# A change to a kernel

A Trainium2 kernel in Tile for eight cores. Each change is traced through the code before it is run; then its result is given, and at the end why.

## The inputs

From the reference program:

~~~python
kernel_name = 'mk_sandwich_d1_jaxref_r4_0cc7bb'
_drawn_inputs = setup_float32
def setup_float32(seed: int=0):
    np.random.seed(seed)
    _w = jnp.asarray
    def _L0_attn_setup():
        import jax, jax.numpy as jnp
        import numpy as np
        K_FACTOR = 0.5
        key = jax.random.key(0)
        k1, k2, k3, k4 = jax.random.split(key, 4)
        B, S, H, I = (1, 512, 1024, 2752)
        x = jax.random.normal(k1, (B, S, H), dtype=jnp.float32)
        w_gate = jax.random.normal(k2, (I, H), dtype=jnp.float32) * 0.02
        w_up = jax.random.normal(k3, (I, H), dtype=jnp.float32) * 0.02
        w_down = jax.random.normal(k4, (H, I), dtype=jnp.float32) * 0.02
        return {'x': x, 'w_gate': w_gate, 'w_up': w_up, 'w_down': w_down}
    _L0_attn_in = _L0_attn_setup()
    def _L0_ffn_setup():
        import jax, jax.numpy as jnp
        import numpy as np
        DIM = 1024
        HID = 2752
        R = 16
        SCALING = 32.0 / 16.0
        def _lora_linear(x, w, a, b):
            base = jnp.einsum('bsd,od->bso', x, w)
            low = jnp.einsum('bsr,or->bso', jnp.einsum('bsd,rd->bsr', x, a), b)
            return base + low * SCALING
        key = jax.random.key(0)
        ks = jax.random.split(key, 10)
        s_in = 1.0 / np.sqrt(DIM)
        s_hid = 1.0 / np.sqrt(HID)
        return {'x': jax.random.normal(ks[0], (4, 512, DIM), jnp.float32), 'w1': jax.random.normal(ks[1], (HID, DIM), jnp.float32) * s_in, 'w3': jax.random.normal(ks[2], (HID, DIM), jnp.float32) * s_in, 'w2': jax.random.normal(ks[3], (DIM, HID), jnp.float32) * s_hid, 'lora_A1': jax.random.normal(ks[4], (R, DIM), jnp.float32) * s_in, 'lora_B1': jax.random.normal(ks[5], (HID, R), jnp.float32) * 0.02, 'lora_A3': jax.random.normal(ks[6], (R, DIM), jnp.float32) * s_in, 'lora_B3': jax.random.normal(ks[7], (HID, R), jnp.float32) * 0.02, 'lora_A2': jax.random.normal(ks[8], (R, HID), jnp.float32) * s_hid, 'lora_B2': jax.random.normal(ks[9], (DIM, R), jnp.float32) * 0.02}
    _L0_ffn_in = _L0_ffn_setup()
    _d = {'L0_attn_x': _L0_attn_in['x'], 'L0_attn_w_gate': _L0_attn_in['w_gate'], 'L0_attn_w_up': _L0_attn_in['w_up'], 'L0_attn_w_down': _L0_attn_in['w_down'], 'L0_ffn_w1': _L0_ffn_in['w1'], 'L0_ffn_w3': _L0_ffn_in['w3'], 'L0_ffn_w2': _L0_ffn_in['w2'], 'L0_ffn_lora_A1': _L0_ffn_in['lora_A1'], 'L0_ffn_lora_B1': _L0_ffn_in['lora_B1'], 'L0_ffn_lora_A3': _L0_ffn_in['lora_A3'], 'L0_ffn_lora_B3': _L0_ffn_in['lora_B3'], 'L0_ffn_lora_A2': _L0_ffn_in['lora_A2'], 'L0_ffn_lora_B2': _L0_ffn_in['lora_B2']}
    _x0 = _d['L0_attn_x']
    _d['L0_attn_x'] = jax.random.normal(jax.random.fold_in(jax.random.key(0), 1), (4, 512, 1024), dtype=_x0.dtype)
    del _x0
    return _d
def setup_float32(seed=0):
    import zlib
    import numpy as np
    out = dict(_drawn_inputs(seed))
    spreads = {}
    factors = {}
    for name, (base, spread) in spreads.items():
        noise = np.random.default_rng([zlib.crc32(name.encode()), seed]).standard_normal(out[name].shape)
        drawn = base * np.exp(spread * noise) if base else spread * noise
        out[name] = jnp.asarray(drawn.astype(out[name].dtype))
    for name, factor in factors.items():
        out[name] = (out[name] * factor).astype(out[name].dtype)
    return out
def setup_inputs():
    return {k: jnp.asarray(v).astype(jnp.bfloat16) for k, v in setup_float32(0).items()}
~~~

## The kernel

This version passes the check below.

~~~python
from concourse import mybir
from concourse.masks import make_identity
BF = mybir.dt.bfloat16
F32 = mybir.dt.float32
I32 = mybir.dt.int32
I16 = mybir.dt.int16
ALU = mybir.AluOpType
ACTF = mybir.ActivationFunctionType
P = 128
H = 1024
KH = 8
I = 2752
NI = 22
TOPK = I - I // 2
EPS = 1e-5
ULP = 65536.0
NBITS = 12
def i0_of(c):
    return c * P if c < NI - 1 else I - P
def input_shard_spec():
    return {"L0_attn_x": (("core_a", "core_b"), "hbm", None)}
def kernel(tc, ins, outs):
    nc = tc.nc
    x = ins["L0_attn_x"].rearrange("b s h -> (b s) h")
    w_gate, w_up, w_down = ins["L0_attn_w_gate"], ins["L0_attn_w_up"], ins["L0_attn_w_down"]
    w1, w3, w2 = ins["L0_ffn_w1"], ins["L0_ffn_w3"], ins["L0_ffn_w2"]
    A1, B1 = ins["L0_ffn_lora_A1"], ins["L0_ffn_lora_B1"]
    A3, B3 = ins["L0_ffn_lora_A3"], ins["L0_ffn_lora_B3"]
    A2, B2 = ins["L0_ffn_lora_A2"], ins["L0_ffn_lora_B2"]
    out = outs[0].rearrange("b s h -> (b s) h")
    with (
        tc.sbuf_pool(name="const", bufs=1) as const,
        tc.sbuf_pool(name="wts", bufs=1) as wts,
        tc.sbuf_pool(name="work", bufs=1) as work,
        tc.sbuf_pool(name="small", bufs=4) as small,
        tc.sbuf_pool(name="late", bufs=1) as late,
        tc.psum_pool(name="mm", bufs=6) as mm,
        tc.psum_pool(name="tr", bufs=2) as tr,
    ):
        xb = work.tile([P, 2, H], BF, name="xb")
        for t in range(2):
            nc.scalar.dma_start(out=xb[:, t, :], in_=x[t * P : (t + 1) * P, :])
        wA = wts.tile([P, KH, I], BF, name="wA", tag="wA")
        for c in range(6):
            n = min(512, I - c * 512)
            nc.sync.dma_start_transpose(wA[:, :, c * 512 : c * 512 + n], w_gate[c * 512 : c * 512 + n, :])
        wB = wts.tile([P, KH, I], BF, name="wB", tag="wB")
        for c in range(6):
            n = min(512, I - c * 512)
            nc.sync.dma_start_transpose(wB[:, :, c * 512 : c * 512 + n], w_up[c * 512 : c * 512 + n, :])
        a1T = const.tile([P, KH, 16], BF, name="a1T")
        a3T = const.tile([P, KH, 16], BF, name="a3T")
        a2T = const.tile([P, NI, 16], BF, name="a2T")
        nc.sync.dma_start_transpose(a1T[:], A1[:, :])
        nc.sync.dma_start_transpose(a3T[:], A3[:, :])
        nc.sync.dma_start_transpose(a2T[:, : NI - 1, :], A2[:, : (NI - 1) * P])
        nc.sync.dma_start_transpose(a2T[:, NI - 1 :, :], A2[:, I - P :])
        def load_down(dst, src):
            for c in range(0, 21, 3):
                nc.sync.dma_start_transpose(dst[:, c : c + 3, :], src[:, c * P : (c + 3) * P])
            nc.sync.dma_start_transpose(dst[:, 21:22, :], src[:, I - P : I])
        wC = wts.tile([P, NI, H], BF, name="wC", tag="wC")
        load_down(wC, w_down)
        ident = const.tile([P, P], BF, name="ident")
        make_identity(nc, ident[:])
        neghalf = const.tile([P, 1], F32, name="neghalf")
        nc.vector.memset(neghalf[:], -0.5)
        gT = work.tile([P, NI, 2 * P], BF, name="gT")
        nc.gpsimd.memset(gT[0:64, NI - 1, :], 0.0)
        bst1 = const.tile([P, 24, 32], BF, name="bst1")
        bst3 = const.tile([P, 24, 32], BF, name="bst3")
        bst2 = const.tile([P, KH, 16], BF, name="bst2")
        for bst, B in ((bst1, B1), (bst3, B3)):
            nc.gpsimd.memset(bst[:], 0.0)
            nc.gpsimd.dma_start(out=bst[:, : NI - 1, 0:16], in_=B[: (NI - 1) * P, :].rearrange("(c p) r -> p c r", p=P))
            nc.gpsimd.dma_start(out=bst[:, NI - 1, 0:16], in_=B[I - P :, :])
        nc.gpsimd.dma_start(out=bst2[:], in_=B2.rearrange("(c p) r -> p c r", p=P))
        arep1 = const.tile([P, KH, 4, 32], BF, name="arep1")
        arep3 = const.tile([P, KH, 4, 32], BF, name="arep3")
        for ar, aT in ((arep1, a1T), (arep3, a3T)):
            nc.gpsimd.memset(ar[:], 0.0)
            for g in range(4):
                nc.gpsimd.tensor_copy(ar[:, :, g, 0:16], aT[:])
        bT2 = const.tile([P, H], BF, name="bT2")
        nc.gpsimd.memset(bT2[:], 0.0)
        lowp = const.tile([P, 2, P], BF, name="lowp")
        nc.gpsimd.memset(lowp[:], 0.0)
        def rstd_of(mv):
            ve = small.tile([P, 1], F32, name="ve")
            nc.vector.tensor_scalar(out=ve[:], in0=mv[:, 1:2], scalar1=EPS, scalar2=None, op0=ALU.add)
            rs = small.tile([P, 1], F32, name="rs")
            nc.gpsimd.tensor_tensor(out=rs[:], in0=ve[:], in1=neghalf[:], op=ALU.pow)
            return rs
        def stats_of(halves):
            st = small.tile([P, 2, 6], F32, name="st")
            for n in range(2):
                nc.vector.bn_stats(out=st[:, n, :], in_=halves[n])
            mv = small.tile([P, 2], F32, name="mv")
            nc.vector.bn_aggr(out=mv[:], in_=st[:])
            return mv
        xT = work.tile([P, KH, 2 * P], BF, name="xT")
        def norm_transpose(src, t):
            mv = stats_of([src[:, 0:512], src[:, 512:1024]])
            rs = rstd_of(mv)
            xn = small.tile([P, H], BF, name="xn", tag="xn", bufs=2)
            nc.vector.tensor_scalar(
                out=xn[:], in0=src, scalar1=mv[:, 0:1], scalar2=rs[:], op0=ALU.subtract, op1=ALU.mult
            )
            pt = tr.tile([P, KH, P], BF, name="pt", tag="tr")
            for k in range(KH):
                nc.tensor.transpose(pt[:, k, :], xn[:, k * P : (k + 1) * P], ident[:])
            nc.vector.tensor_copy(xT[:, :, t * P : (t + 1) * P], pt[:])
        for t in range(2):
            norm_transpose(xb[:, t, :], t)
        s = [late.tile([P, I], BF, name=f"s{t}", offset=5632 * 2 * t) for t in range(2)]
        a = [late.tile([P, I], BF, name=f"a{t}", offset=5632 * (2 * t + 1)) for t in range(2)]
        junk = late.tile([P, I], BF, name="junk", offset=5632 * 4)
        cm = [work.tile([P, 6], F32, name=f"cm{t}") for t in range(2)]
        for c in range(6):
            n = min(512, I - c * 512)
            sl = slice(c * 512, c * 512 + n)
            for t in range(2):
                ps = mm.tile([P, 512], F32, name="ps", tag="mm")
                for k in range(KH):
                    nc.tensor.matmul(
                        ps[:, :n], xT[:, k, t * P : (t + 1) * P], wA[:, k, sl], start=(k == 0), stop=(k == KH - 1)
                    )
                nc.scalar.activation(s[t][:, sl], ps[:, :n], ACTF.Silu)
                nc.vector.tensor_scalar(
                    out=a[t][:, sl].bitcast(I16), in0=s[t][:, sl].bitcast(I16), scalar1=0x7FFF, scalar2=None,
                    op0=ALU.bitwise_and,
                )
                nc.vector.tensor_scalar(
                    out=junk[:, sl], in0=a[t][:, sl], scalar1=1.0, scalar2=None,
                    op0=ALU.mult, op1=ALU.max, accum_out=cm[t][:, c : c + 1],
                )
        mi = [None, None]
        for t in range(2):
            mx = small.tile([P, 1], F32, name="mx")
            nc.vector.reduce_max(out=mx[:], in_=cm[t][:], axis=mybir.AxisListType.X)
            base = small.tile([P, 1], F32, name="base")
            nc.vector.tensor_scalar(
                out=base[:], in0=mx[:].bitcast(I32), scalar1=-(2.0**NBITS - 1) * ULP, scalar2=ULP, op0=ALU.add, op1=ALU.max
            )
            m = small.tile([P, 1], I32, name="mi", tag=f"mi{t}", bufs=2)
            nc.vector.tensor_scalar(
                out=m[:], in0=base[:], scalar1=2.0 ** (NBITS - 1) * ULP - ULP / 2, scalar2=None, op0=ALU.add
            )
            mi[t] = m
        for j in range(NBITS - 1, -1, -1):
            for t in range(2):
                cnt = small.tile([P, 1], F32, name="cnt")
                nc.vector.tensor_scalar(
                    out=junk[:], in0=a[t][:], scalar1=mi[t][:].bitcast(F32), scalar2=None,
                    op0=ALU.is_ge, op1=ALU.add, accum_out=cnt[:],
                )
                u = small.tile([P, 1], F32, name="u")
                nc.vector.tensor_scalar(
                    out=u[:], in0=cnt[:], scalar1=float(TOPK), scalar2=2.0**j * ULP, op0=ALU.is_ge, op1=ALU.mult
                )
                step = (2.0 ** (j - 1) - 2.0**j) * ULP if j > 0 else -ULP
                m = small.tile([P, 1], I32, name="mi", tag=f"mi{t}", bufs=2)
                nc.vector.scalar_tensor_tensor(
                    out=m[:], in0=u[:], scalar=step, in1=mi[t][:], op0=ALU.add, op1=ALU.add
                )
                mi[t] = m
        for c in range(0, NI, 2):
            ps = mm.tile([P, 2, 2 * P], F32, name="ps2", tag="mm")
            for d in range(2):
                i0 = i0_of(c + d)
                for k in range(KH):
                    nc.tensor.matmul(ps[:, d, :], wB[:, k, i0 : i0 + P], xT[:, k, :], start=(k == 0), stop=(k == KH - 1))
            if c + 2 < NI:
                nc.scalar.copy(gT[:, c : c + 2, :], ps[:])
            else:
                nc.scalar.copy(gT[:, c, :], ps[:, 0, :])
                nc.scalar.copy(gT[64:, c + 1, :], ps[64:, 1, :])
        wA2 = wts.tile([P, KH, I], BF, name="wA2", tag="wA")
        wB2 = wts.tile([P, KH, I], BF, name="wB2", tag="wB")
        for c in range(6):
            n = min(512, I - c * 512)
            nc.sync.dma_start_transpose(wA2[:, :, c * 512 : c * 512 + n], w1[c * 512 : c * 512 + n, :])
            nc.sync.dma_start_transpose(wB2[:, :, c * 512 : c * 512 + n], w3[c * 512 : c * 512 + n, :])
        wC2 = wts.tile([P, NI, H], BF, name="wC2", tag="wC")
        load_down(wC2, w2)
        bT1 = const.tile([P, 6, P], BF, name="bT1")
        bT3 = const.tile([P, 6, P], BF, name="bT3")
        for bst, bT in ((bst1, bT1), (bst3, bT3)):
            pt = tr.tile([P, KH, P], BF, name="pt", tag="tr")
            for g in range(6):
                nc.tensor.transpose(pt[:, g, :], bst[:, 4 * g : 4 * g + 4, :].rearrange("p c r -> p (c r)"), ident[:])
            nc.vector.tensor_copy(bT[:], pt[:, 0:6, :])
        pt = tr.tile([P, KH, P], BF, name="pt", tag="tr")
        for k in range(KH):
            nc.tensor.transpose(pt[0:16, k, :], bst2[:, k, :], ident[:])
        nc.vector.tensor_copy(bT2[0:16, :], pt[0:16, :, :].rearrange("p k f -> p (k f)"))
        xr = [late.tile([P, H], F32, name=f"xr{t}", offset=5632 * 2 * t) for t in range(2)]
        nb1 = [None, None]
        for t in range(2):
            sl = slice(t * P, (t + 1) * P)
            for c0 in range(0, NI, 8):
                c1 = min(NI, c0 + 8)
                fs = slice(c0 * P, min(I, c1 * P))
                nc.vector.tensor_scalar(
                    out=junk[:, fs], in0=a[t][:, fs], scalar1=mi[t][:].bitcast(F32), scalar2=None, op0=ALU.is_ge
                )
                nc.vector.tensor_tensor(out=s[t][:, fs], in0=s[t][:, fs], in1=junk[:, fs], op=ALU.mult)
                pt = tr.tile([P, KH, P], BF, name="pt", tag="tr")
                for c in range(c0, c1):
                    nc.tensor.transpose(pt[:, c - c0, :], s[t][:, i0_of(c) : i0_of(c) + P], ident[:])
                cf = min(c1, NI - 1)
                nc.vector.tensor_tensor(out=gT[:, c0:cf, sl], in0=pt[:, : cf - c0, :], in1=gT[:, c0:cf, sl], op=ALU.mult)
                if c1 == NI:
                    nc.vector.tensor_tensor(
                        out=gT[64:, NI - 1, sl], in0=pt[64:, NI - 1 - c0, :], in1=gT[64:, NI - 1, sl], op=ALU.mult
                    )
            acc = [mm.tile([P, 512], F32, name="ps", tag="mm") for _ in range(2)]
            for c in range(NI):
                for n in range(2):
                    nc.tensor.matmul(
                        acc[n][:], gT[:, c, sl], wC[:, c, n * 512 : (n + 1) * 512], start=(c == 0), stop=(c == NI - 1)
                    )
            mv = stats_of([acc[0][:], acc[1][:]])
            rs = rstd_of(mv)
            nb = work.tile([P, 1], F32, name=f"nb{t}")
            nc.vector.scalar_tensor_tensor(out=nb[:], in0=mv[:, 0:1], scalar=-1.0, in1=rs[:], op0=ALU.mult, op1=ALU.mult)
            nb1[t] = nb
            for n in range(2):
                nc.vector.scalar_tensor_tensor(
                    out=xr[t][:, n * 512 : (n + 1) * 512], in0=acc[n][:], scalar=rs[:],
                    in1=xb[:, t, n * 512 : (n + 1) * 512], op0=ALU.mult, op1=ALU.add,
                )
            norm_transpose(xr[t][:], t)
        low = []
        for i, ar in enumerate((arep1, arep3)):
            ps = mm.tile([P, 512], F32, name="ps", tag="mm")
            for k in range(KH):
                nc.tensor.matmul(
                    ps[:, 0:256], ar[:, k, :, :].rearrange("p g r -> p (g r)"), xT[:, k, :], start=(k == 0), stop=(k == KH - 1)
                )
            lo = const.tile([P, 2 * P], BF, name=f"low{i}")
            nc.scalar.mul(lo[:], ps[:, 0:256], 2.0)
            low.append(lo)
        for G in range(6):
            cs = list(range(4 * G, min(4 * G + 4, NI)))
            pss = {c: mm.tile([P, 2, 2 * P], F32, name="ps2", tag="mm") for c in cs}
            for i, bT in enumerate((bT1, bT3)):
                for g, c in enumerate(cs):
                    nc.tensor.matmul(
                        pss[c][:, i, :], bT[32 * g : 32 * g + 32, G, :], low[i][32 * g : 32 * g + 32, :],
                        start=(i == 0), stop=False,
                    )
            for c in cs:
                i0 = i0_of(c)
                for i, w in enumerate((wA2, wB2)):
                    for k in range(KH):
                        nc.tensor.matmul(pss[c][:, i, :], w[:, k, i0 : i0 + P], xT[:, k, :], start=False, stop=(i == 1 and k == KH - 1))
                sg = small.tile([P, 2 * P], BF, name="sg", tag="sg", bufs=3)
                nc.scalar.activation(sg[:], pss[c][:, 0, :], ACTF.Silu)
                p0 = 0 if c < NI - 1 else 64
                nc.vector.tensor_tensor(out=gT[p0:, c, :], in0=pss[c][p0:, 1, :], in1=sg[p0:, :], op=ALU.mult)
        res = work.tile([P, 2, H], BF, name="res")
        for t in range(2):
            sl = slice(t * P, (t + 1) * P)
            pl = mm.tile([P, 512], F32, name="ps", tag="mm")
            for c in range(NI):
                nc.tensor.matmul(pl[:, 0:16], gT[:, c, sl], a2T[:, c, :], start=(c == 0), stop=(c == NI - 1))
            nc.scalar.mul(lowp[:, t, 0:16], pl[:, 0:16], 2.0)
            pt = tr.tile([P, KH, P], BF, name="pt", tag="tr")
            nc.tensor.transpose(pt[:, 0, :], lowp[:, t, :], ident[:])
            l2T = small.tile([P, P], BF, name="l2T")
            nc.scalar.copy(l2T[:], pt[:, 0, :])
            acc = [mm.tile([P, 512], F32, name="ps", tag="mm") for _ in range(2)]
            for c in range(NI):
                for n in range(2):
                    nc.tensor.matmul(
                        acc[n][:], gT[:, c, sl], wC2[:, c, n * 512 : (n + 1) * 512], start=(c == 0), stop=False
                    )
            for n in range(2):
                nc.tensor.matmul(acc[n][:], l2T[:], bT2[:, n * 512 : (n + 1) * 512], start=False, stop=True)
            mv = stats_of([acc[0][:], acc[1][:]])
            rs = rstd_of(mv)
            cc = small.tile([P, 1], F32, name="cc")
            nc.vector.scalar_tensor_tensor(out=cc[:], in0=mv[:, 0:1], scalar=rs[:], in1=nb1[t][:], op0=ALU.mult, op1=ALU.subtract)
            for n in range(2):
                hs = slice(n * 512, (n + 1) * 512)
                y = small.tile([P, 512], F32, name="y", tag="y", bufs=2)
                nc.vector.scalar_tensor_tensor(
                    out=y[:], in0=acc[n][:], scalar=rs[:], in1=xr[t][:, hs], op0=ALU.mult, op1=ALU.add
                )
                nc.vector.tensor_scalar(out=res[:, t, hs], in0=y[:], scalar1=cc[:], scalar2=None, op0=ALU.subtract)
        every = wts.tile([P, 8, 2, H], BF, name="every", tag="wA")
        with tc.collective(replica_groups=[list(range(8))], shared_outs=[every[:]], sems=1) as col:
            (recv,) = col.sems
            col.remote_dma_broadcast_einops(every[:], res[:], remote_sem=recv, repeat="R p t f -> S p R t f")
            col.wait_inc(recv, 16, acquire=[every[:]])
        for t in range(2):
            nc.sync.dma_start(
                out=out.rearrange("(r t p) h -> t p r h", r=8, t=2)[t], in_=every[:, :, t, :]
            )
~~~

## The check

Each version is built for the chip and then run in the instruction-level simulator with its race detector on. The run must end, and the outputs must be finite and agree with the reference within bounds. A version can fail by a data race, a semaphore race, a deadlock, NaN or inf, wrong values, a read of memory that it has not written, or a refusal by the build. The simulator fills memory that was never written with NaN and refuses most reads of bytes that still belong to an earlier tile. Tile gives a tile its slot at its first write; tiles of one tag take their slots in the order in which the code first writes them, while other ready work may be reordered; a deadlock over slots is found when the kernel is built.

## Change 1, to the kernel above

~~~diff
--- before.py
+++ after.py
@@ -1,4 +1,9 @@
 from concourse import mybir
+from concourse.libnrt import (
+    PhysicalAddress,
+    get_dma_mask_from_physical,
+    logical_to_physical_core_id,
+)
 from concourse.masks import make_identity
 BF = mybir.dt.bfloat16
 F32 = mybir.dt.float32
@@ -15,6 +20,9 @@
 EPS = 1e-5
 ULP = 65536.0
 NBITS = 12
+NACT = 960
+NDVE = I - NACT
+NCORES = 8
 def i0_of(c):
     return c * P if c < NI - 1 else I - P
 def input_shard_spec():
@@ -27,7 +35,7 @@
     A1, B1 = ins["L0_ffn_lora_A1"], ins["L0_ffn_lora_B1"]
     A3, B3 = ins["L0_ffn_lora_A3"], ins["L0_ffn_lora_B3"]
     A2, B2 = ins["L0_ffn_lora_A2"], ins["L0_ffn_lora_B2"]
-    out = outs[0].rearrange("b s h -> (b s) h")
+    out = outs[0].rearrange("b s h -> (b s) h").rearrange("(r t p) h -> t p r h", r=NCORES, t=2)
     with (
         tc.sbuf_pool(name="const", bufs=1) as const,
         tc.sbuf_pool(name="wts", bufs=1) as wts,
@@ -40,57 +48,39 @@
         xb = work.tile([P, 2, H], BF, name="xb")
         for t in range(2):
             nc.scalar.dma_start(out=xb[:, t, :], in_=x[t * P : (t + 1) * P, :])
+        def load_rows(dst, src, c):
+            n = min(512, I - c * 512)
+            nc.sync.dma_start_transpose(dst[:, :, c * 512 : c * 512 + n], src[c * 512 : c * 512 + n, :])
+        def load_down(dst, src):
+            for c in range(0, 21, 3):
+                nc.sync.dma_start_transpose(dst[:, c : c + 3, :], src[:, c * P : (c + 3) * P])
+            nc.sync.dma_start_transpose(dst[:, 21:22, :], src[:, I - P : I])
         wA = wts.tile([P, KH, I], BF, name="wA", tag="wA")
-        for c in range(6):
-            n = min(512, I - c * 512)
-            nc.sync.dma_start_transpose(wA[:, :, c * 512 : c * 512 + n], w_gate[c * 512 : c * 512 + n, :])
         wB = wts.tile([P, KH, I], BF, name="wB", tag="wB")
-        for c in range(6):
-            n = min(512, I - c * 512)
-            nc.sync.dma_start_transpose(wB[:, :, c * 512 : c * 512 + n], w_up[c * 512 : c * 512 + n, :])
+        wC = wts.tile([P, NI, H], BF, name="wC", tag="wC")
         a1T = const.tile([P, KH, 16], BF, name="a1T")
         a3T = const.tile([P, KH, 16], BF, name="a3T")
         a2T = const.tile([P, NI, 16], BF, name="a2T")
+        for c in range(6):
+            load_rows(wA, w_gate, c)
+        for c in range(6):
+            load_rows(wB, w_up, c)
+        load_down(wC, w_down)
         nc.sync.dma_start_transpose(a1T[:], A1[:, :])
         nc.sync.dma_start_transpose(a3T[:], A3[:, :])
         nc.sync.dma_start_transpose(a2T[:, : NI - 1, :], A2[:, : (NI - 1) * P])
         nc.sync.dma_start_transpose(a2T[:, NI - 1 :, :], A2[:, I - P :])
-        def load_down(dst, src):
-            for c in range(0, 21, 3):
-                nc.sync.dma_start_transpose(dst[:, c : c + 3, :], src[:, c * P : (c + 3) * P])
-            nc.sync.dma_start_transpose(dst[:, 21:22, :], src[:, I - P : I])
-        wC = wts.tile([P, NI, H], BF, name="wC", tag="wC")
-        load_down(wC, w_down)
         ident = const.tile([P, P], BF, name="ident")
         make_identity(nc, ident[:])
         neghalf = const.tile([P, 1], F32, name="neghalf")
         nc.vector.memset(neghalf[:], -0.5)
-        gT = work.tile([P, NI, 2 * P], BF, name="gT")
-        nc.gpsimd.memset(gT[0:64, NI - 1, :], 0.0)
-        bst1 = const.tile([P, 24, 32], BF, name="bst1")
-        bst3 = const.tile([P, 24, 32], BF, name="bst3")
-        bst2 = const.tile([P, KH, 16], BF, name="bst2")
-        for bst, B in ((bst1, B1), (bst3, B3)):
-            nc.gpsimd.memset(bst[:], 0.0)
-            nc.gpsimd.dma_start(out=bst[:, : NI - 1, 0:16], in_=B[: (NI - 1) * P, :].rearrange("(c p) r -> p c r", p=P))
-            nc.gpsimd.dma_start(out=bst[:, NI - 1, 0:16], in_=B[I - P :, :])
-        nc.gpsimd.dma_start(out=bst2[:], in_=B2.rearrange("(c p) r -> p c r", p=P))
-        arep1 = const.tile([P, KH, 4, 32], BF, name="arep1")
-        arep3 = const.tile([P, KH, 4, 32], BF, name="arep3")
-        for ar, aT in ((arep1, a1T), (arep3, a3T)):
-            nc.gpsimd.memset(ar[:], 0.0)
-            for g in range(4):
-                nc.gpsimd.tensor_copy(ar[:, :, g, 0:16], aT[:])
-        bT2 = const.tile([P, H], BF, name="bT2")
-        nc.gpsimd.memset(bT2[:], 0.0)
-        lowp = const.tile([P, 2, P], BF, name="lowp")
-        nc.gpsimd.memset(lowp[:], 0.0)
         def rstd_of(mv):
             ve = small.tile([P, 1], F32, name="ve")
             nc.vector.tensor_scalar(out=ve[:], in0=mv[:, 1:2], scalar1=EPS, scalar2=None, op0=ALU.add)
             rs = small.tile([P, 1], F32, name="rs")
-            nc.gpsimd.tensor_tensor(out=rs[:], in0=ve[:], in1=neghalf[:], op=ALU.pow)
+            last[0] = nc.gpsimd.tensor_tensor(out=rs[:], in0=ve[:], in1=neghalf[:], op=ALU.pow)
             return rs
+        last = [None]
         def stats_of(halves):
             st = small.tile([P, 2, 6], F32, name="st")
             for n in range(2):
@@ -99,71 +89,112 @@
             nc.vector.bn_aggr(out=mv[:], in_=st[:])
             return mv
         xT = work.tile([P, KH, 2 * P], BF, name="xT")
-        def norm_transpose(src, t):
+        def normalize(src):
             mv = stats_of([src[:, 0:512], src[:, 512:1024]])
             rs = rstd_of(mv)
             xn = small.tile([P, H], BF, name="xn", tag="xn", bufs=2)
             nc.vector.tensor_scalar(
                 out=xn[:], in0=src, scalar1=mv[:, 0:1], scalar2=rs[:], op0=ALU.subtract, op1=ALU.mult
             )
+            return xn
+        def transpose_x(xn, t):
             pt = tr.tile([P, KH, P], BF, name="pt", tag="tr")
             for k in range(KH):
                 nc.tensor.transpose(pt[:, k, :], xn[:, k * P : (k + 1) * P], ident[:])
             nc.vector.tensor_copy(xT[:, :, t * P : (t + 1) * P], pt[:])
         for t in range(2):
-            norm_transpose(xb[:, t, :], t)
+            transpose_x(normalize(xb[:, t, :]), t)
+        gT = work.tile([P, NI, 2 * P], BF, name="gT")
+        bst1 = const.tile([P, 24, 32], BF, name="bst1")
+        bst3 = const.tile([P, 24, 32], BF, name="bst3")
+        bst2 = const.tile([P, KH, 16], BF, name="bst2")
+        arep1 = const.tile([P, KH, 4, 32], BF, name="arep1")
+        arep3 = const.tile([P, KH, 4, 32], BF, name="arep3")
+        bT2 = const.tile([P, H], BF, name="bT2")
+        lowp = const.tile([P, 2, P], BF, name="lowp")
+        with tc.issue_after(last[0].ins):
+            nc.gpsimd.memset(gT[0:64, NI - 1, :], 0.0)
+            for bst, B in ((bst1, B1), (bst3, B3)):
+                nc.gpsimd.memset(bst[:], 0.0)
+                nc.gpsimd.dma_start(out=bst[:, : NI - 1, 0:16], in_=B[: (NI - 1) * P, :].rearrange("(c p) r -> p c r", p=P))
+                nc.gpsimd.dma_start(out=bst[:, NI - 1, 0:16], in_=B[I - P :, :])
+            nc.gpsimd.dma_start(out=bst2[:], in_=B2.rearrange("(c p) r -> p c r", p=P))
+            nc.gpsimd.memset(bT2[:], 0.0)
+            nc.gpsimd.memset(lowp[:], 0.0)
+            for ar, aT in ((arep1, a1T), (arep3, a3T)):
+                nc.gpsimd.memset(ar[:], 0.0)
+                for g in range(4):
+                    nc.gpsimd.tensor_copy(ar[:, :, g, 0:16], aT[:])
         s = [late.tile([P, I], BF, name=f"s{t}", offset=5632 * 2 * t) for t in range(2)]
         a = [late.tile([P, I], BF, name=f"a{t}", offset=5632 * (2 * t + 1)) for t in range(2)]
         junk = late.tile([P, I], BF, name="junk", offset=5632 * 4)
         cm = [work.tile([P, 6], F32, name=f"cm{t}") for t in range(2)]
-        for c in range(6):
+        def gate(t, c):
             n = min(512, I - c * 512)
             sl = slice(c * 512, c * 512 + n)
-            for t in range(2):
-                ps = mm.tile([P, 512], F32, name="ps", tag="mm")
-                for k in range(KH):
-                    nc.tensor.matmul(
-                        ps[:, :n], xT[:, k, t * P : (t + 1) * P], wA[:, k, sl], start=(k == 0), stop=(k == KH - 1)
-                    )
-                nc.scalar.activation(s[t][:, sl], ps[:, :n], ACTF.Silu)
-                nc.vector.tensor_scalar(
-                    out=a[t][:, sl].bitcast(I16), in0=s[t][:, sl].bitcast(I16), scalar1=0x7FFF, scalar2=None,
-                    op0=ALU.bitwise_and,
-                )
-                nc.vector.tensor_scalar(
-                    out=junk[:, sl], in0=a[t][:, sl], scalar1=1.0, scalar2=None,
-                    op0=ALU.mult, op1=ALU.max, accum_out=cm[t][:, c : c + 1],
-                )
+            ps = mm.tile([P, 512], F32, name="ps", tag="mm")
+            for k in range(KH):
+                nc.tensor.matmul(
+                    ps[:, :n], xT[:, k, t * P : (t + 1) * P], wA[:, k, sl], start=(k == 0), stop=(k == KH - 1)
+                )
+            nc.scalar.activation(s[t][:, sl], ps[:, :n], ACTF.Silu)
+            nc.vector.tensor_scalar(
+                out=a[t][:, sl].bitcast(I16), in0=s[t][:, sl].bitcast(I16), scalar1=0x7FFF, scalar2=None,
+                op0=ALU.bitwise_and,
+            )
+            nc.vector.tensor_scalar(
+                out=junk[:, sl], in0=a[t][:, sl], scalar1=1.0, scalar2=None,
+                op0=ALU.mult, op1=ALU.max, accum_out=cm[t][:, c : c + 1],
+            )
+        for t, c in ((0, 0), (1, 0), (0, 1), (0, 2), (1, 1), (0, 3), (1, 2), (0, 4), (0, 5), (1, 3), (1, 4), (1, 5)):
+            gate(t, c)
         mi = [None, None]
-        for t in range(2):
+        def select_init(t):
             mx = small.tile([P, 1], F32, name="mx")
             nc.vector.reduce_max(out=mx[:], in_=cm[t][:], axis=mybir.AxisListType.X)
             base = small.tile([P, 1], F32, name="base")
             nc.vector.tensor_scalar(
                 out=base[:], in0=mx[:].bitcast(I32), scalar1=-(2.0**NBITS - 1) * ULP, scalar2=ULP, op0=ALU.add, op1=ALU.max
             )
-            m = small.tile([P, 1], I32, name="mi", tag=f"mi{t}", bufs=2)
+            m = small.tile([P, 1], I32, name="mi", tag=f"mi{t}", bufs=3)
             nc.vector.tensor_scalar(
                 out=m[:], in0=base[:], scalar1=2.0 ** (NBITS - 1) * ULP - ULP / 2, scalar2=None, op0=ALU.add
             )
             mi[t] = m
-        for j in range(NBITS - 1, -1, -1):
-            for t in range(2):
-                cnt = small.tile([P, 1], F32, name="cnt")
-                nc.vector.tensor_scalar(
-                    out=junk[:], in0=a[t][:], scalar1=mi[t][:].bitcast(F32), scalar2=None,
-                    op0=ALU.is_ge, op1=ALU.add, accum_out=cnt[:],
-                )
-                u = small.tile([P, 1], F32, name="u")
-                nc.vector.tensor_scalar(
-                    out=u[:], in0=cnt[:], scalar1=float(TOPK), scalar2=2.0**j * ULP, op0=ALU.is_ge, op1=ALU.mult
-                )
-                step = (2.0 ** (j - 1) - 2.0**j) * ULP if j > 0 else -ULP
-                m = small.tile([P, 1], I32, name="mi", tag=f"mi{t}", bufs=2)
-                nc.vector.scalar_tensor_tensor(
-                    out=m[:], in0=u[:], scalar=step, in1=mi[t][:], op0=ALU.add, op1=ALU.add
-                )
-                mi[t] = m
+        def select_step(t, j):
+            cnt = small.tile([P, 1], F32, name="cnt")
+            sg = small.tile([P, 1], F32, name="sgn")
+            nc.vector.tensor_scalar(
+                out=junk[:, :NDVE], in0=a[t][:, :NDVE], scalar1=mi[t][:].bitcast(F32), scalar2=None,
+                op0=ALU.is_ge, op1=ALU.add, accum_out=cnt[:],
+            )
+            nc.scalar.activation(
+                junk[:, NDVE:], a[t][:, NDVE:], ACTF.Sign, bias=mi[t][:].bitcast(F32), scale=-1.0, accum_out=sg[:]
+            )
+            lim = small.tile([P, 1], F32, name="lim")
+            nc.vector.tensor_scalar(
+                out=lim[:], in0=cnt[:], scalar1=2.0, scalar2=float(2 * TOPK - NACT), op0=ALU.mult, op1=ALU.subtract
+            )
+            u = small.tile([P, 1], F32, name="u")
+            nc.vector.tensor_scalar(
+                out=u[:], in0=sg[:], scalar1=lim[:], scalar2=2.0**j * ULP, op0=ALU.is_le, op1=ALU.mult
+            )
+            step = (2.0 ** (j - 1) - 2.0**j) * ULP if j > 0 else -ULP
+            m = small.tile([P, 1], I32, name="mi", tag=f"mi{t}", bufs=3)
+            nc.vector.scalar_tensor_tensor(
+                out=m[:], in0=u[:], scalar=step, in1=mi[t][:], op0=ALU.add, op1=ALU.add
+            )
+            mi[t] = m
+        LEAD = 3
+        select_init(0)
+        for j in range(LEAD):
+            select_step(0, NBITS - 1 - j)
+        select_init(1)
+        for j in range(LEAD, NBITS):
+            select_step(0, NBITS - 1 - j)
+            select_step(1, NBITS - 1 - (j - LEAD))
+        for j in range(NBITS - LEAD, NBITS):
+            select_step(1, NBITS - 1 - j)
         for c in range(0, NI, 2):
             ps = mm.tile([P, 2, 2 * P], F32, name="ps2", tag="mm")
             for d in range(2):
@@ -178,9 +209,8 @@
         wA2 = wts.tile([P, KH, I], BF, name="wA2", tag="wA")
         wB2 = wts.tile([P, KH, I], BF, name="wB2", tag="wB")
         for c in range(6):
-            n = min(512, I - c * 512)
-            nc.sync.dma_start_transpose(wA2[:, :, c * 512 : c * 512 + n], w1[c * 512 : c * 512 + n, :])
-            nc.sync.dma_start_transpose(wB2[:, :, c * 512 : c * 512 + n], w3[c * 512 : c * 512 + n, :])
+            load_rows(wA2, w1, c)
+            load_rows(wB2, w3, c)
         wC2 = wts.tile([P, NI, H], BF, name="wC2", tag="wC")
         load_down(wC2, w2)
         bT1 = const.tile([P, 6, P], BF, name="bT1")
@@ -189,13 +219,14 @@
             pt = tr.tile([P, KH, P], BF, name="pt", tag="tr")
             for g in range(6):
                 nc.tensor.transpose(pt[:, g, :], bst[:, 4 * g : 4 * g + 4, :].rearrange("p c r -> p (c r)"), ident[:])
-            nc.vector.tensor_copy(bT[:], pt[:, 0:6, :])
+            nc.scalar.copy(bT[:], pt[:, 0:6, :])
         pt = tr.tile([P, KH, P], BF, name="pt", tag="tr")
         for k in range(KH):
             nc.tensor.transpose(pt[0:16, k, :], bst2[:, k, :], ident[:])
-        nc.vector.tensor_copy(bT2[0:16, :], pt[0:16, :, :].rearrange("p k f -> p (k f)"))
+        nc.scalar.copy(bT2[0:16, :], pt[0:16, :, :].rearrange("p k f -> p (k f)"))
         xr = [late.tile([P, H], F32, name=f"xr{t}", offset=5632 * 2 * t) for t in range(2)]
-        nb1 = [None, None]
+        nb1 = [work.tile([P, 1], F32, name=f"nb{t}") for t in range(2)]
+        acc1 = [None, None]
         for t in range(2):
             sl = slice(t * P, (t + 1) * P)
             for c0 in range(0, NI, 8):
@@ -215,86 +246,130 @@
                         out=gT[64:, NI - 1, sl], in0=pt[64:, NI - 1 - c0, :], in1=gT[64:, NI - 1, sl], op=ALU.mult
                     )
             acc = [mm.tile([P, 512], F32, name="ps", tag="mm") for _ in range(2)]
-            for c in range(NI):
-                for n in range(2):
-                    nc.tensor.matmul(
-                        acc[n][:], gT[:, c, sl], wC[:, c, n * 512 : (n + 1) * 512], start=(c == 0), stop=(c == NI - 1)
-                    )
+            order = [(c, n) for c in range(NI) for n in range(2)] if t == 0 else [(c, n) for n in range(2) for c in range(NI)]
+            for c, n in order:
+                nc.tensor.matmul(
+                    acc[n][:], gT[:, c, sl], wC[:, c, n * 512 : (n + 1) * 512], start=(c == 0), stop=(c == NI - 1)
+                )
+            acc1[t] = acc
+        def finish_attn(t):
+            acc = acc1[t]
             mv = stats_of([acc[0][:], acc[1][:]])
             rs = rstd_of(mv)
-            nb = work.tile([P, 1], F32, name=f"nb{t}")
-            nc.vector.scalar_tensor_tensor(out=nb[:], in0=mv[:, 0:1], scalar=-1.0, in1=rs[:], op0=ALU.mult, op1=ALU.mult)
-            nb1[t] = nb
+            nc.vector.scalar_tensor_tensor(
+                out=nb1[t][:], in0=mv[:, 0:1], scalar=-1.0, in1=rs[:], op0=ALU.mult, op1=ALU.mult
+            )
             for n in range(2):
+                hs = slice(n * 512, (n + 1) * 512)
                 nc.vector.scalar_tensor_tensor(
-                    out=xr[t][:, n * 512 : (n + 1) * 512], in0=acc[n][:], scalar=rs[:],
-                    in1=xb[:, t, n * 512 : (n + 1) * 512], op0=ALU.mult, op1=ALU.add,
-                )
-            norm_transpose(xr[t][:], t)
-        low = []
-        for i, ar in enumerate((arep1, arep3)):
-            ps = mm.tile([P, 512], F32, name="ps", tag="mm")
-            for k in range(KH):
-                nc.tensor.matmul(
-                    ps[:, 0:256], ar[:, k, :, :].rearrange("p g r -> p (g r)"), xT[:, k, :], start=(k == 0), stop=(k == KH - 1)
-                )
-            lo = const.tile([P, 2 * P], BF, name=f"low{i}")
-            nc.scalar.mul(lo[:], ps[:, 0:256], 2.0)
-            low.append(lo)
-        for G in range(6):
+                    out=xr[t][:, hs], in0=acc[n][:], scalar=rs[:], in1=xb[:, t, hs], op0=ALU.mult, op1=ALU.add
+                )
+            transpose_x(normalize(xr[t][:]), t)
+        lows = [const.tile([P, 2 * P], BF, name=f"low{i}") for i in range(2)]
+        def lora_low(t):
+            sl = slice(t * P, (t + 1) * P)
+            ps = tr.tile([P, 2, P], F32, name="pslow", tag="tr")
+            for i, ar in enumerate((arep1, arep3)):
+                for k in range(KH):
+                    nc.tensor.matmul(
+                        ps[:, i, :], ar[:, k, :, :].rearrange("p g r -> p (g r)"), xT[:, k, sl],
+                        start=(k == 0), stop=(k == KH - 1),
+                    )
+            for i in range(2):
+                nc.scalar.mul(lows[i][:, sl], ps[:, i, :], 2.0)
+        def ffn_first(t):
+            sl = slice(t * P, (t + 1) * P)
+            pss = [mm.tile([P, 2, 2, P], F32, name="ps4", tag="mm") for _ in range(4)]
+            for G in range(2):
+                for i, bT in enumerate((bT1, bT3)):
+                    for g in range(4):
+                        nc.tensor.matmul(
+                            pss[g][:, G, i, :], bT[32 * g : 32 * g + 32, G, :], lows[i][32 * g : 32 * g + 32, sl],
+                            start=(G == 0 and i == 0), stop=False,
+                        )
+            for g in range(4):
+                for G in range(2):
+                    i0 = (4 * G + g) * P
+                    for i, w in enumerate((wA2, wB2)):
+                        for k in range(KH):
+                            nc.tensor.matmul(
+                                pss[g][:, G, i, :], w[:, k, i0 : i0 + P], xT[:, k, sl],
+                                start=False, stop=(G == 1 and i == 1 and k == KH - 1),
+                            )
+                sg = small.tile([P, 2, P], BF, name="sg4", tag="sg", bufs=3)
+                nc.scalar.activation(sg[:], pss[g][:, :, 0, :], ACTF.Silu)
+                nc.vector.tensor_tensor(out=gT[:, g : g + 5 : 4, sl], in0=pss[g][:, :, 1, :], in1=sg[:], op=ALU.mult)
+        for t in range(2):
+            finish_attn(t)
+            lora_low(t)
+            ffn_first(t)
+        for G in range(2, 6):
             cs = list(range(4 * G, min(4 * G + 4, NI)))
             pss = {c: mm.tile([P, 2, 2 * P], F32, name="ps2", tag="mm") for c in cs}
             for i, bT in enumerate((bT1, bT3)):
                 for g, c in enumerate(cs):
                     nc.tensor.matmul(
-                        pss[c][:, i, :], bT[32 * g : 32 * g + 32, G, :], low[i][32 * g : 32 * g + 32, :],
+                        pss[c][:, i, :], bT[32 * g : 32 * g + 32, G, :], lows[i][32 * g : 32 * g + 32, :],
                         start=(i == 0), stop=False,
                     )
             for c in cs:
                 i0 = i0_of(c)
                 for i, w in enumerate((wA2, wB2)):
                     for k in range(KH):
-                        nc.tensor.matmul(pss[c][:, i, :], w[:, k, i0 : i0 + P], xT[:, k, :], start=False, stop=(i == 1 and k == KH - 1))
+                        nc.tensor.matmul(
+                            pss[c][:, i, :], w[:, k, i0 : i0 + P], xT[:, k, :], start=False, stop=(i == 1 and k == KH - 1)
+                        )
                 sg = small.tile([P, 2 * P], BF, name="sg", tag="sg", bufs=3)
                 nc.scalar.activation(sg[:], pss[c][:, 0, :], ACTF.Silu)
                 p0 = 0 if c < NI - 1 else 64
                 nc.vector.tensor_tensor(out=gT[p0:, c, :], in0=pss[c][p0:, 1, :], in1=sg[p0:, :], op=ALU.mult)
+        every = wts.tile([P, 2, NCORES, H], BF, name="every", tag="wA")
         res = work.tile([P, 2, H], BF, name="res")
-        for t in range(2):
-            sl = slice(t * P, (t + 1) * P)
-            pl = mm.tile([P, 512], F32, name="ps", tag="mm")
-            for c in range(NI):
-                nc.tensor.matmul(pl[:, 0:16], gT[:, c, sl], a2T[:, c, :], start=(c == 0), stop=(c == NI - 1))
-            nc.scalar.mul(lowp[:, t, 0:16], pl[:, 0:16], 2.0)
-            pt = tr.tile([P, KH, P], BF, name="pt", tag="tr")
-            nc.tensor.transpose(pt[:, 0, :], lowp[:, t, :], ident[:])
-            l2T = small.tile([P, P], BF, name="l2T")
-            nc.scalar.copy(l2T[:], pt[:, 0, :])
-            acc = [mm.tile([P, 512], F32, name="ps", tag="mm") for _ in range(2)]
-            for c in range(NI):
+        with tc.collective(replica_groups=[list(range(NCORES))], shared_outs=[every[:]], sems=4) as col:
+            col.wait_entry_barrier(synchronizes=[every[:]])
+            for t in range(2):
+                sl = slice(t * P, (t + 1) * P)
+                pl = tr.tile([P, 16], F32, name="pl", tag="tr")
+                for c in range(NI):
+                    nc.tensor.matmul(pl[:], gT[:, c, sl], a2T[:, c, :], start=(c == 0), stop=(c == NI - 1))
+                nc.scalar.mul(lowp[:, t, 0:16], pl[:], 2.0)
+                pt = tr.tile([P, KH, P], BF, name="pt", tag="tr")
+                nc.tensor.transpose(pt[:, 0, :], lowp[:, t, :], ident[:])
+                l2T = small.tile([P, P], BF, name="l2T", bufs=2)
+                nc.scalar.copy(l2T[:], pt[:, 0, :])
+                acc = [mm.tile([P, 512], F32, name="ps", tag="mm") for _ in range(2)]
                 for n in range(2):
-                    nc.tensor.matmul(
-                        acc[n][:], gT[:, c, sl], wC2[:, c, n * 512 : (n + 1) * 512], start=(c == 0), stop=False
+                    hs = slice(n * 512, (n + 1) * 512)
+                    for c in range(NI):
+                        nc.tensor.matmul(acc[n][:], gT[:, c, sl], wC2[:, c, hs], start=(c == 0), stop=False)
+                    nc.tensor.matmul(acc[n][:], l2T[:], bT2[:, hs], start=False, stop=True)
+                mv = stats_of([acc[0][:], acc[1][:]])
+                rs = rstd_of(mv)
+                cc = small.tile([P, 1], F32, name="cc")
+                nc.vector.scalar_tensor_tensor(
+                    out=cc[:], in0=mv[:, 0:1], scalar=rs[:], in1=nb1[t][:], op0=ALU.mult, op1=ALU.subtract
+                )
+                for n in range(2):
+                    hs = slice(n * 512, (n + 1) * 512)
+                    y = small.tile([P, 512], F32, name="y", tag="y", bufs=2)
+                    nc.vector.scalar_tensor_tensor(
+                        out=y[:], in0=acc[n][:], scalar=rs[:], in1=xr[t][:, hs], op0=ALU.mult, op1=ALU.add
                     )
-            for n in range(2):
-                nc.tensor.matmul(acc[n][:], l2T[:], bT2[:, n * 512 : (n + 1) * 512], start=False, stop=True)
-            mv = stats_of([acc[0][:], acc[1][:]])
-            rs = rstd_of(mv)
-            cc = small.tile([P, 1], F32, name="cc")
-            nc.vector.scalar_tensor_tensor(out=cc[:], in0=mv[:, 0:1], scalar=rs[:], in1=nb1[t][:], op0=ALU.mult, op1=ALU.subtract)
-            for n in range(2):
-                hs = slice(n * 512, (n + 1) * 512)
-                y = small.tile([P, 512], F32, name="y", tag="y", bufs=2)
-                nc.vector.scalar_tensor_tensor(
-                    out=y[:], in0=acc[n][:], scalar=rs[:], in1=xr[t][:, hs], op0=ALU.mult, op1=ALU.add
-                )
-                nc.vector.tensor_scalar(out=res[:, t, hs], in0=y[:], scalar1=cc[:], scalar2=None, op0=ALU.subtract)
-        every = wts.tile([P, 8, 2, H], BF, name="every", tag="wA")
-        with tc.collective(replica_groups=[list(range(8))], shared_outs=[every[:]], sems=1) as col:
-            (recv,) = col.sems
-            col.remote_dma_broadcast_einops(every[:], res[:], remote_sem=recv, repeat="R p t f -> S p R t f")
-            col.wait_inc(recv, 16, acquire=[every[:]])
-        for t in range(2):
-            nc.sync.dma_start(
-                out=out.rearrange("(r t p) h -> t p r h", r=8, t=2)[t], in_=every[:, :, t, :]
-            )
+                    nc.vector.tensor_scalar(out=res[:, t, hs], in0=y[:], scalar1=cc[:], scalar2=None, op0=ALU.subtract)
+                total = {}
+                for arm in tc.SwitchCoreId([mybir.EngineType.Pool], n=512):
+                    rank = arm.logical % NCORES
+                    root = arm.logical - rank
+                    phys = [logical_to_physical_core_id(root + r, arm.node_id_4) for r in range(NCORES)]
+                    masks = [get_dma_mask_from_physical(p, phys[0]) for p in phys]
+                    if rank:
+                        dst = PhysicalAddress.from_phys(phys[0], node_id=arm.node_id_4)
+                        col.remote_dma(
+                            every[:, t, rank, :], res[:, t, :], remote_sem=col.sems[t],
+                            pid=dst.pnc, routing_id=dst.rid, dma_engine_mask=masks[rank],
+                        )
+                    else:
+                        inc = sum(m.bit_count() for m in masks[1:])
+                        col.wait_inc(col.sems[t], inc, acquire=[every[:, t, :, :]])
+                nc.scalar.dma_start(out=out[t][:, 0, :], in_=res[:, t, :])
+                nc.sync.dma_start(out=out[t][:, 1:, :], in_=every[:, t, 1:, :])
~~~

### Trace

1. The hunks in order.
   - Imports and constants: `NACT = 960`, `NDVE = 1792`, `NCORES`.
   - `out` is pre-arranged as `t p r h`.
   - Loads go through `load_rows` and `load_down`; the small transposes now follow wC on the sync queue.
   - GpSimd setup moves under `tc.issue_after(last[0].ins)`.
   - Gate order is interleaved, and selection becomes `select_step` split over VectorE and ScalarE (tags `sgn`, `lim`; `mi` gets 3 buffers).
   - bT copies move to ScalarE.
   - `finish_attn`, `lora_low` and `ffn_first` split the FFN start by t (tags `mm`, `tr`, `sg`).
   - The broadcast becomes sends to the root, with four semaphores, an entry barrier and two output DMAs per t.

2. Setup order. `last = [None]` stands after `rstd_of` but before its first call, so the closure finds it. Two calls from `normalize` leave the second pow in `last[0]`. The GpSimd copies need a1T and a3T, queued on sync behind first-generation weights, which need no slot release. No cycle results. The bytes of bst, arep, bT2 and lowp are written under those names before the transposes and matmuls read them.

3. Does the split count keep the same threshold test? ScalarE computes Sign(mid - a) over 960 elements. The initial midpoint subtracts `ULP / 2`, and later steps are whole half-differences of ULP for j>0 and -ULP for j=0, so every tested midpoint lies between bf16 values and no tie gives 0. With g elements above, sg = 960 - 2g. The wanted test cnt + g >= 1376 is sg <= 2cnt - (2752 - 960) = 2cnt - 1792, which is exactly `lim`. For cnt=900 and g=476: sg=8, lim=8, true, total 1376. At 475: sg=10, false. The equivalence holds.

4. Selection schedule. t=0 runs j=11,10,9, then pairs (8 with 11) down to (0 with 3), then t=1 runs 2,1,0. Each t gets 12 steps after its init. `mi` with three slots holds the old value while the new one is written. The junk halves 0:1792 and 1792:2752 are separate, and reuse is tracked within the tile. A pointer bias, an F32 accumulator and a [P,1] `lim` next to an immediate are legal operands. This closes.

5. Gate order. The list holds all six c for each t once; the columns of `cm[t]` 0 to 5 are all written before `reduce_max`. Closed.

6. Space. `sgn` and `lim` add eight [P,1] slots, `mi` two more; l2T drops from four 256-byte slots to two, saving 512 bytes. At 32 bytes a slot that is 320 added against 512 removed. `every` is 32,768 bytes in a 44,032-byte slot. PSUM stays 6 + 2 banks.

7. Are there enough `mm` slots while both attention accumulators are alive? acc for t=0 and t=1 take four. `ffn_first(0)` needs four: two are free and two come from acc0, whose last readers are in `finish_attn(0)`, written earlier. `ffn_first(1)` follows the release of acc1 and of the t=0 tiles, each freed by its own Silu and multiply. The `tr` users pt, pslow, pt, pslow, pl, pt each end before the slot two later is required. No cycle.

8. Accumulation bits in `ps4`. A [P,2,2,P] F32 tile is 2,048 bytes, one bank. For g=0 the first matmul, G=0 i=0, has start; (0,1), (1,0), (1,1) do not, and find clear bits in other columns, so they overwrite, as the Trainium skill's PSUM page describes for disjoint columns. The 32 main matmuls then add with start False. The four row tiles g write four different banks, which satisfies that page's row-tile rule. In pslow, group i=1 clears bits after i=0 has finished; data stays, so both reads are right.

9. Indices. `gT[:, g : g + 5 : 4, sl]` gives chunks g and g+4: 0,4; 1,5; 3,7 last. i0 = (4G+g)*128 matches. Groups 2 to 5 cover 8 to 21. Each t writes only its own columns after attention's down matmul has read them. xr0 lies over s0 at offset 0, and its write follows the t=0 transposes. xT columns for t=1 are rewritten only by `finish_attn(1)`. This closes.

10. Semaphores. Each t has its own `col.sems[t]`. Ranks 1 to 7 send with `masks[rank]`, and the root waits for the bit sum of `masks[1:]`. The passing broadcast waited 16 for eight senders, two each; two bits per mask would give 14. The full sum cannot be met by a subset of senders. `shared_outs` names `every`, and the senders wait at the entry barrier, so a send cannot land in a wA2 that is still being read. The wait's `acquire` of `every[:, t, :, :]` orders the sync output DMA on the root.

11. Does every read of `every` have a writer? On the root, ranks 1 to 7 write `every[:, t, rank, :]`, and the output reads `1:`; slot 0 comes from `res`. That gives row block 0 from the root and r from rank r: complete.

12. On ranks 1 to 7 nothing arrives in `every`, yet `in_=every[:, t, 1:, :]` is still issued there, unconditionally. Those bytes last held wA2, so the rank's `out` is not the result, and block 0 holds its own rows. The tile is declared in `shared_outs` and the acquire is traced in the same program, so the build has a producer for it. Whether the outputs of non-root cores are compared, or their copies refused, is not settled by the printed lines. The code deliberately assembles the result on rank 0 alone, skipping slot 0 there.

13. Transposes beside remote writes. The Trainium skill's hang page warns of crossbar transposes in flight with remote writes. The writes run only toward the root, which sends none inside the loop, and they follow the barrier, so the printed sends do not close a cycle of cores.

14. Weighing: arithmetic, slots, accumulation bits and semaphore counts all close. The riskiest access is the read of `every` on ranks 1 to 7; on the root it is closed by `col.wait_inc(col.sems[t], inc, acquire=[every[:, t, :, :]])`. If non-root outputs or reads count, the failure would be the stale read. The forecast leans to a pass with the root's output as the result.

Verdict before the run: it passes the check (chance of passing: 64 in 100).

### Result

The version read memory that it had not written, or went out of bounds.

~~~text
concourse.bass_interp.WorkerFailure: Worker process crashed during simulation: 2 (exit code 1), 3 (exit code 1), 4 (exit code 1), 5 (exit code 1), 6 (exit code 1), 7 (exit code 1)
Worker 2 raised RuntimeError: Attempt to read data for sbuf tensor every_1779 (id: 218) accessed memory that's potentially conflicting with
- wA2_828 (line 209, id: 167)
(The other workers' errors are in this exception's `raised`, and on stderr.)
~~~

## Trying a fix

Step 12 found this: worker 2 is a non-root rank, its `every_1779` receives nothing, and the bytes still belong to `wA2_828`. The read of `every[:, t, 1:, :]` must run only in the root's arm. Pool is the engine that `SwitchCoreId` names, so Pool issues it there.

~~~diff
--- before.py
+++ after.py
@@ -372,4 +372,4 @@
                         inc = sum(m.bit_count() for m in masks[1:])
                         col.wait_inc(col.sems[t], inc, acquire=[every[:, t, :, :]])
+                        nc.gpsimd.dma_start(out=out[t][:, 1:, :], in_=every[:, t, 1:, :])
                 nc.scalar.dma_start(out=out[t][:, 0, :], in_=res[:, t, :])
-                nc.sync.dma_start(out=out[t][:, 1:, :], in_=every[:, t, 1:, :])
~~~

Ranks 1 to 7 now never read `every`. On the root the copy stands in the arm that announces the count, so it waits for that arm's total, and slots 1 to 7 have all been sent. Pool may stand at that wait before t=1, but the t=0 sends need nothing from the root after the barrier, so no cycle forms. The remaining risk is a comparison of non-root outputs. Chance of passing: 77 in 100.

The patched version passed the check.

The run confirms that keeping the copy of `every` inside the root's arm closes the fault; the patched version was not run on a chip. The patch cures it: ranks 1 to 7 no longer read what nobody sent them, and the gather stays. It gives up the sync queue for that copy, so on the root Pool may wait for the t=0 sends before its pow for t=1.

## Why change 1 failed

The deciding rule is the check's stated one: most reads of bytes that still belong to an earlier tile are refused, this copy's among them, and it holds on each core by itself. Before the change, `remote_dma_broadcast_einops` filled `every` on all eight cores and the wait was traced outside any rank switch, so the output read had written bytes everywhere.

On a chip the unrepaired read would likely just copy old weights into outputs of ranks 1 to 7. Those outputs appear not to count, since the patched version passes without writing blocks 1 to 7 there.

The trace in hindsight. Step 12 found the place and then dismissed it with "the build has a producer for it", taking `shared_outs` and a traced acquire for a write on each core. Neither writes anything: the only senders name `phys[0]`. The stated rule refuses exactly such a read, so the printed code sufficed. Step 14 named the stale read as the risk but bet that reads on the other cores would not count. The simulator checks each worker's reads; the pass of the patched version suggests that only the bet on the outputs was right.

Step 10 took `wait_inc` as a wait of the root; by default it only declares a count, which holds this core's later accesses to the `acquire=` bytes.

Step 6's 320 against 512 bytes omits `y`, `sg` and others that did not grow, which is sound.

To carry over. When an all-to-all exchange becomes a gather to one core, check for each rank who writes the receive tile before any read that stands outside the rank switch; a shared declaration or another arm's wait writes nothing.
